# A change to a kernel

A Trainium2 kernel in Tile for eight cores. Each change is traced through the code before it is run; then its result is given, and at the end why.

## The reference

~~~python
import numpy as np
import jax
import jax.numpy as jnp
def _softmax(x, axis=-1):
    return jax.nn.softmax(x, axis=axis)
def _gelu(x):
    return jax.nn.gelu(x, approximate=True)
def _silu(x):
    return jax.nn.silu(x)
def _sigmoid(x):
    return jax.nn.sigmoid(x)
def _layernorm(x, axis=-1, eps=1e-05):
    m = jnp.mean(x, axis=axis, keepdims=True)
    v = jnp.var(x, axis=axis, keepdims=True)
    return (x - m) / jnp.sqrt(v + eps)
def _scatter_add(tgt, idx, src, axis=0):
    return tgt.at[idx].add(src)
def _segment_sum(src, seg, n):
    return jax.ops.segment_sum(src, seg, n)
kernel_name = 'mk_seq_postln_d1_jaxref_r2_ef2616'
def setup_float32(seed: int=0):
    np.random.seed(seed)
    _w = jnp.asarray
    def _L0_attn_setup():
        import jax, jax.numpy as jnp
        import numpy as np
        B, N, D = (4, 2048, 512)
        H, M = (16, 128)
        DH = D // H
        def _feature_map(t, omega):
            t_omega = jnp.einsum('bhnd,dm->bhnm', t, omega)
            norm_sq = 0.5 * jnp.sum(t * t, axis=-1, keepdims=True)
            return jnp.exp(t_omega - norm_sq)
        key = jax.random.key(0)
        ks = jax.random.split(key, 6)
        x = jax.random.normal(ks[0], (B, N, D), dtype=jnp.float32)
        Wqkv = jax.random.normal(ks[1], (D, 3 * D), dtype=jnp.float32) * 0.02
        bqkv = jnp.zeros((3 * D,), dtype=jnp.float32)
        Wout = jax.random.normal(ks[2], (D, D), dtype=jnp.float32) * 0.02
        bout = jnp.zeros((D,), dtype=jnp.float32)
        omega = jax.random.normal(ks[3], (DH, M), dtype=jnp.float32)
        return {'x': x, 'Wqkv': Wqkv, 'bqkv': bqkv, 'Wout': Wout, 'bout': bout, 'omega': omega}
    _L0_attn_in = _L0_attn_setup()
    def _L0_ffn_setup():
        import jax, jax.numpy as jnp
        import numpy as np
        R = 64
        key = jax.random.key(0)
        k1, k2, k3 = jax.random.split(key, 3)
        B, S, D_IN, D_OUT = (8, 2048, 512, 512)
        x = jax.random.normal(k1, (B, S, D_IN), dtype=jnp.float32)
        weight = jax.random.normal(k2, (D_OUT, D_IN), dtype=jnp.float32) * (1.0 / np.sqrt(D_IN))
        disha = jax.random.normal(k3, (R, D_OUT), dtype=jnp.float32) * 0.01
        return {'x': x, 'weight': weight, 'disha': disha}
    _L0_ffn_in = _L0_ffn_setup()
    _d = {'L0_attn_x': _L0_attn_in['x'], 'L0_attn_Wqkv': _L0_attn_in['Wqkv'], 'L0_attn_bqkv': _L0_attn_in['bqkv'], 'L0_attn_Wout': _L0_attn_in['Wout'], 'L0_attn_bout': _L0_attn_in['bout'], 'L0_attn_omega': _L0_attn_in['omega'], 'L0_ffn_weight': _L0_ffn_in['weight'], 'L0_ffn_disha': _L0_ffn_in['disha']}
    _x0 = _d['L0_attn_x']
    _d['L0_attn_x'] = jax.random.normal(jax.random.fold_in(jax.random.key(0), 1), (8, 2048, 512), dtype=_x0.dtype)
    del _x0
    return _d
def reference_float32(L0_attn_x, L0_attn_Wqkv, L0_attn_bqkv, L0_attn_Wout, L0_attn_bout, L0_attn_omega, L0_ffn_weight, L0_ffn_disha):
    def _L0_attn_ref(x, Wqkv, bqkv, Wout, bout, omega):
        import jax, jax.numpy as jnp
        import numpy as np
        B, N, D = (4, 2048, 512)
        H, M = (16, 128)
        DH = D // H
        def _feature_map(t, omega):
            t_omega = jnp.einsum('bhnd,dm->bhnm', t, omega)
            norm_sq = 0.5 * jnp.sum(t * t, axis=-1, keepdims=True)
            return jnp.exp(t_omega - norm_sq)
        b, n, d = x.shape
        qkv = x @ Wqkv + bqkv
        q, k, v = jnp.split(qkv, 3, axis=-1)
        def to_heads(t):
            return t.reshape(b, n, H, DH).transpose(0, 2, 1, 3)
        q, k, v = (to_heads(q), to_heads(k), to_heads(v))
        q_prime = _feature_map(q, omega)
        k_prime = _feature_map(k, omega)
        k_sum = jnp.sum(k_prime, axis=2)
        denominator = jnp.einsum('bhnm,bhm->bhn', q_prime, k_sum)[..., None]
        k_v = jnp.einsum('bhnm,bhnd->bhmd', k_prime, v)
        numerator = jnp.einsum('bhnm,bhmd->bhnd', q_prime, k_v)
        out = numerator / (denominator + 1e-06)
        out = out.transpose(0, 2, 1, 3).reshape(b, n, d)
        return out @ Wout + bout
    def _L0_ffn_ref(x, weight, disha):
        import jax, jax.numpy as jnp
        import numpy as np
        R = 64
        result = jnp.einsum('bsd,od->bso', x, weight)
        r = disha.shape[0]
        pooled = x.reshape(*x.shape[:-1], x.shape[-1] // r, r).sum(axis=-2)
        return result + pooled @ disha
    x = L0_attn_x
    x = _layernorm(x + _L0_attn_ref(x, L0_attn_Wqkv, L0_attn_bqkv, L0_attn_Wout, L0_attn_bout, L0_attn_omega), axis=-1)
    x = _layernorm(x + _L0_ffn_ref(x, L0_ffn_weight, L0_ffn_disha), axis=-1)
    return x
_drawn_inputs = setup_float32
def setup_float32(seed=0):
    import zlib
    import numpy as np
    out = dict(_drawn_inputs(seed))
    spreads = {'L0_attn_bqkv': (0.0, 0.1), 'L0_attn_bout': (0.0, 0.1)}
    factors = {}
    for name, (base, spread) in spreads.items():
        noise = np.random.default_rng([zlib.crc32(name.encode()), seed]).standard_normal(out[name].shape)
        drawn = base * np.exp(spread * noise) if base else spread * noise
        out[name] = jnp.asarray(drawn.astype(out[name].dtype))
    for name, factor in factors.items():
        out[name] = (out[name] * factor).astype(out[name].dtype)
    return out
def setup_inputs():
    return {k: jnp.asarray(v).astype(jnp.bfloat16) for k, v in setup_float32(0).items()}
def reference(**inputs):
    out = reference_float32(**{k: v.astype(jnp.float32) for k, v in inputs.items()})
    return jax.tree.map(lambda v: v.astype(jnp.bfloat16), out)
~~~

## The kernel

This version passes the check below.

~~~python
import ml_dtypes
import numpy as np
import concourse.bass as bass
import concourse.tile as tile
from concourse import mybir
from concourse.libnrt import (
    PhysicalAddress,
    get_dma_mask_from_physical,
    logical_to_physical_core_id,
)
BF = mybir.dt.bfloat16
F32 = mybir.dt.float32
ACTF = mybir.ActivationFunctionType
ALU = mybir.AluOpType
ET = mybir.EngineType
N = 2048
D = 512
H = 16
M = 128
C = 512
NCH = N // C
T = 128
NT = N // T
NC2 = NT // 2
NB_T = 8
NB_KP = 5
LN_EPS = 1e-5
ATT_EPS = 1e-6
def input_shard_spec():
    return {"L0_attn_x": (("core_a", "core_b", "hbm"), None, None)}
def kernel(tc, ins, outs):
    nc = tc.nc
    x = ins["L0_attn_x"][0]
    Wqkv = ins["L0_attn_Wqkv"]
    bqkv = ins["L0_attn_bqkv"]
    Wout = ins["L0_attn_Wout"]
    bout = ins["L0_attn_bout"]
    omega = ins["L0_attn_omega"]
    ffw = ins["L0_ffn_weight"]
    disha = ins["L0_ffn_disha"]
    out = outs[0]
    mm = nc.tensor.matmul
    V, S, G = nc.vector, nc.scalar, nc.gpsimd
    with (
        tc.tile_pool(name="const", bufs=1) as cp,
        tc.tile_pool(name="work", bufs=2) as wp,
        tc.tile_pool(name="psum", bufs=1, space=bass.MemoryType.PSUM) as pp,
        tc.tile_pool(name="recv", bufs=1) as rp,
    ):
        p1cm = tc.tile_pool(name="ph1", bufs=1)
        p1 = p1cm.__enter__()
        recv = [rp.tile([128, 7, 2, D], BF, name=f"recv{c}") for c in range(NC2 - 1)]
        warm = p1.tile([128, D], BF, name="warm")
        V.memset(warm[:], 0.0)
        xT = cp.tile([128, 4, N], BF, name="xT")
        wk = p1.tile([128, 4, D], BF, name="wk")
        wv = p1.tile([128, 4, D], BF, name="wv")
        wq = cp.tile([128, 4, D], BF, name="wq")
        wo = cp.tile([128, 4, D], BF, name="wo")
        om = cp.tile([128, M], BF, name="om")
        brow = cp.tile([12, 128], BF, name="brow")
        brow2 = cp.tile([4, 128], BF, name="brow2")
        bvb = cp.tile([128, H, 32], BF, name="bvb")
        dsh2 = p1.tile([128, D], BF, name="dsh2")
        wT = p1.tile([128, 4, D], BF, name="wT")
        ident = cp.tile([128, 128], BF, name="ident")
        eye = nc.inline_tensor(np.eye(128, dtype=ml_dtypes.bfloat16), name="eye")
        wview = Wqkv.rearrange("(k p) n -> p k n", p=128)
        G.dma_start(out=brow[:], in_=bqkv.rearrange("(a p) -> a p", p=128))
        G.dma_start(out=ident[:], in_=eye[:, :])
        nc.scalar.dma_start(out=wk[:, :, 0:256], in_=wview[:, :, D : D + 256])
        for k0 in (0, 2):
            nc.sync.dma_start_transpose(
                out=xT[:, k0 : k0 + 2, 0:C], in_=x[0:C, k0 * 128 : (k0 + 2) * 128]
            )
        nc.scalar.dma_start(
            out=om[:], in_=omega[:, :].unsqueeze(0).to_broadcast([4, 32, M])
        )
        nc.scalar.dma_start(out=wk[:, :, 256:D], in_=wview[:, :, D + 256 : 2 * D])
        G.dma_start(out=brow2[:], in_=bout.rearrange("(a p) -> a p", p=128))
        nc.scalar.dma_start(out=wv[:], in_=wview[:, :, 2 * D : 3 * D])
        nc.scalar.dma_start(
            out=bvb[:].rearrange("p h d -> p (h d)"),
            in_=bqkv[2 * D : 3 * D].partition_broadcast(128),
        )
        S.preload_act_table_set("natural_log_exp_and_others")
        for t0 in range(C, N, C):
            nc.sync.dma_start_transpose(out=xT[:, :, t0 : t0 + C], in_=x[t0 : t0 + C, :])
        nc.sync.dma_start_transpose(out=wT[:], in_=ffw[:, :])
        nc.sync.dma_start(out=dsh2[0:64, :], in_=disha[:, :])
        nc.sync.dma_start(out=dsh2[64:128, :], in_=disha[:, :])
        nc.sync.dma_start(out=wq[:], in_=wview[:, :, 0:D])
        nc.sync.dma_start(out=wo[:], in_=Wout.rearrange("(k p) n -> p k n", p=128))
        neghalf = cp.tile([128, M], BF, name="neghalf")
        onesm = cp.tile([128, 128], BF, name="onesm")
        V.memset(neghalf[:], -0.5)
        V.memset(onesm[:], 1.0 / D)
        c0e = cp.tile([128, 2], F32, name="c0e")
        V.memset(c0e[:, 0:1], 0.0)
        G.memset(c0e[:, 1:2], LN_EPS)
        vaug = [p1.tile([128, 4, H, 33], BF, name=f"vaug{i}") for i in range(2)]
        for i in range(2):
            V.memset(vaug[i][:, :, :, 32:33], 1.0)
        bcol = cp.tile([128, 16], F32, name="bcol")
        kvk = cp.tile([128, H, 33], BF, name="kvk")
        w3 = cp.tile([128, 4, D], BF, name="w3")
        def psmm(name):
            return pp.tile([128, D], F32, name=name, tag="mm", bufs=2)
        ndt = pp.tile([128, 2, D], F32, name="ndt")
        order = {ET.PE, ET.Activation, ET.DVE, ET.Pool}
        cm = tc.manual_schedule(engines=order)
        cm.__enter__()
        BQ, BK, BO = 0, 4, 12
        def kproj_mm(c, g):
            ps = psmm("ps_k")
            for k in range(4):
                mm(
                    ps[:],
                    lhsT=wk[:, k, g * 128 : (g + 1) * 128],
                    rhs=xT[:, k, c * C : (c + 1) * C],
                    start=k == 0,
                    stop=k == 3,
                )
            return ps
        def kproj_ev(g, ps):
            tT = wp.tile([128, C], BF, name="kT", tag="tT", bufs=NB_T)
            tsq = wp.tile([128, C], BF, name="ksq", tag="tsq", bufs=NB_T)
            V.tensor_scalar(
                out=tT[:], in0=ps[:], scalar1=bcol[:, BK + g : BK + g + 1],
                scalar2=None, op0=ALU.add,
            )
            V.tensor_mul(tsq[:], tT[:], tT[:])
            return tT, tsq
        def kproj(c, g):
            return kproj_ev(g, kproj_mm(c, g))
        def vproj(c, t):
            ps = psmm("ps_v")
            tok = slice(c * C + t * 128, c * C + (t + 1) * 128)
            for k in range(4):
                mm(ps[:], lhsT=xT[:, k, tok], rhs=wv[:, k, :], start=k == 0, stop=k == 3)
            V.tensor_add(
                vaug[c % 2][:, t, :, 0:32],
                ps[:].rearrange("p (h d) -> p h d", d=32),
                bvb[:],
            )
        def phis():
            return [
                pp.tile([128, 2, C], F32, name=f"phi{i}", tag=f"phi{i}", bufs=1)
                for i in range(2)
            ]
        def kphi(tT, tsq):
            ph = phis()
            for t in range(4):
                tok = slice(t * 128, (t + 1) * 128)
                for p, (src, w) in enumerate(((tT, om), (tsq, neghalf))):
                    for h in range(4):
                        r = slice(32 * h, 32 * h + 32)
                        mm(
                            ph[h // 2][:, h % 2, tok],
                            lhsT=src[r, tok],
                            rhs=w[r, :],
                            start=(t == 0 and p == 0),
                            stop=(t == 3 and p == 1),
                            skip_group_check=True,
                        )
            kp = wp.tile([128, 4, C], BF, name="kp", tag="kp", bufs=NB_KP)
            for i in range(2):
                S.activation(kp[:, 2 * i : 2 * i + 2, :], ph[i][:], ACTF.Exp)
            return kp
        kvps = [
            ndt[:, i, 0:264].rearrange("p (h d) -> p h d", d=33) for i in range(2)
        ]
        kvseen = [0, 0]
        def kvacc(c, g, t, kp):
            for h in range(4):
                hd = 4 * g + h
                b = hd // 8
                kvseen[b] += 1
                mm(
                    kvps[b][:, hd % 8, :],
                    lhsT=kp[:, h, t * 128 : (t + 1) * 128],
                    rhs=vaug[c % 2][:, t, hd, :],
                    start=kvseen[b] == 1,
                    stop=kvseen[b] == 8 * 16,
                    skip_group_check=True,
                )
        def w3prep():
            w1 = p1.tile([128, 4, D], F32, name="w1")
            w1b = wT
            rm = p1.tile([128, 4], F32, name="rm")
            for k in range(4):
                G.tensor_tensor(out=w1[:, k, :], in0=wT[:, k, :], in1=dsh2[:], op=ALU.add)
                blk = w1[:, k, k * 128 : (k + 1) * 128]
                G.tensor_tensor(out=blk, in0=blk, in1=ident[:], op=ALU.add)
            yield
            for k in range(4):
                S.activation(
                    w1b[:, k, :], w1[:, k, :], ACTF.Copy, scale=1.0 / D,
                    accum_out=rm[:, k : k + 1],
                )
                if k % 2:
                    yield
            for k in range(4):
                G.tensor_scalar(
                    out=w1[:, k, :], in0=w1[:, k, :], scalar1=rm[:, k : k + 1],
                    scalar2=None, op0=ALU.subtract,
                )
                G.tensor_copy(w1b[:, k, :], w1[:, k, :])
            for _ in range(4):
                yield
            ps = psmm("ps_cm")
            for k in range(4):
                mm(ps[:], lhsT=onesm[:], rhs=w1b[:, k, :], start=k == 0, stop=k == 3)
            cmean = p1.tile([128, D], F32, name="cmean")
            V.tensor_copy(cmean[:], ps[:])
            for k in range(4):
                G.tensor_sub(w3[:, k, :], w1[:, k, :], cmean[:])
            yield
        qts, qlate = {}, []
        zst, zs, e4s, osb, attns = {}, {}, {}, {}, {}
        pend = []
        def qproj(c, g, later=False):
            ps = psmm("ps_q")
            for k in range(4):
                mm(
                    ps[:],
                    lhsT=wq[:, k, g * 128 : (g + 1) * 128],
                    rhs=xT[:, k, c * C : (c + 1) * C],
                    start=k == 0,
                    stop=k == 3,
                )
            if later:
                qlate.append((c, g, ps))
            else:
                qproj_ev(c, g, ps)
        def qproj_ev(c, g, ps):
            qsquare(*qbias(c, g, ps))
        def qbias(c, g, ps):
            tT = wp.tile([128, C], BF, name="qT", tag="tT", bufs=NB_T)
            V.tensor_scalar(
                out=tT[:], in0=ps[:], scalar1=bcol[:, BQ + g : BQ + g + 1],
                scalar2=None, op0=ALU.add,
            )
            return c, g, tT
        def qsquare(c, g, tT):
            tsq = wp.tile([128, C], BF, name="qsq", tag="tsq", bufs=NB_T)
            V.tensor_mul(tsq[:], tT[:], tT[:])
            qts[(c, g)] = (tT, tsq)
        def add_bout(c, k, eng):
            xc = xT[:, k, c * C : (c + 1) * C]
            eng.tensor_scalar(
                out=xc, in0=xc, scalar1=bcol[:, BO + k : BO + k + 1],
                scalar2=None, op0=ALU.add,
            )
        def qphi(s):
            return qphi_exp(qphi_mm(s))
        def qphi_mm(s):
            ph = phis()
            tok = slice(s % 4 * T, s % 4 * T + T)
            for p, w in enumerate((om, neghalf)):
                for g in range(4):
                    src = qts[(s // 4, g)][p]
                    for h in range(4):
                        r = slice(32 * h, 32 * h + 32)
                        mm(
                            ph[h // 2][:, h % 2, g * T : (g + 1) * T],
                            lhsT=w[r, :],
                            rhs=src[r, tok],
                            start=p == 0 and g == 0,
                            stop=p == 1 and g == 3,
                            skip_group_check=True,
                        )
            return ph
        def qphi_exp(ph):
            qp = wp.tile([128, 4, 4 * T], BF, name="qp", tag="kp", bufs=NB_KP)
            for i in range(2):
                S.activation(qp[:, 2 * i : 2 * i + 2, :], ph[i][:], ACTF.Exp)
            return qp
        def numden(qp):
            for g in range(4):
                for h in range(4):
                    lo = (4 * (g % 2) + h) * 33
                    mm(
                        ndt[:, g // 2, lo : lo + 33],
                        lhsT=qp[:, h, g * T : (g + 1) * T],
                        rhs=kvk[:, 4 * g + h, :],
                        start=True,
                        stop=True,
                        skip_group_check=True,
                    )
        def attn_mul(mid=()):
            nv = ndt[:, :, 0:264].rearrange("p i (h d) -> p i h d", d=33)
            rec = p2.tile([128, 2, 8, 1], F32, name="rec", tag="rec", bufs=2)
            at = p2.tile([128, 2, 8, 32], BF, name="at", tag="at", bufs=2)
            V.tensor_scalar(
                out=rec[:], in0=nv[:, :, :, 32:33], scalar1=ATT_EPS, scalar2=None,
                op0=ALU.add,
            )
            for a in mid:
                scale(*a)
            V.reciprocal(rec[:], rec[:])
            V.tensor_mul(at[:], nv[:, :, :, 0:32], rec[:].to_broadcast([128, 2, 8, 32]))
            return at
        def attn_tr(s, at, eng):
            attn_tr_mm(at)
            attn_cp(s, eng)
        def attn_tr_mm(at):
            for i in range(2):
                for q in range(2):
                    lo = 264 + 64 * q
                    nc.tensor.transpose(
                        ndt[:, i, lo : lo + 64].bitcast(BF),
                        at[:, i, 4 * q : 4 * q + 4, :].rearrange("p h d -> p (h d)"),
                        ident[:],
                    )
        def attn_cp(s, eng):
            attns[s] = p2.tile([128, 2, 2, T], BF, name="attn", tag="attn", bufs=2)
            src = ndt[:, :, 264:392].bitcast(BF).rearrange("p i (q n) -> p i q n", q=2)
            if eng is S:
                S.copy(attns[s][:], src)
            else:
                V.tensor_copy(attns[s][:], src)
        def wout(s):
            wout_part(s, psmm("ps_y"), 0, 4)
        def wout_part(s, ps, lo, hi):
            if lo == 0:
                zst[s] = (
                    p2.tile([128, 4, T], BF, name="zT", tag="zT", bufs=3),
                    p2.tile([128, 4, T], BF, name="zq", tag="zq", bufs=3),
                )
            for do in range(lo, hi):
                for k in range(4):
                    mm(
                        ps[:, (do - lo) * T : (do - lo + 1) * T],
                        lhsT=wo[:, k, do * 128 : (do + 1) * 128],
                        rhs=attns[s][:, k // 2, k % 2, :],
                        start=k == 0,
                        stop=k == 3,
                    )
            V.tensor_add(
                zst[s][0][:, lo:hi, :],
                ps[:, 0 : (hi - lo) * T].rearrange("p (k n) -> p k n", n=T),
                xT[:, lo:hi, s * T : (s + 1) * T],
            )
        def zsq(s, eng, lo=0, hi=4):
            z, zq = (t[:, lo:hi, :] for t in zst[s])
            if eng is S:
                S.activation(zq, z, ACTF.Square)
            else:
                eng.tensor_tensor(out=zq, in0=z, in1=z, op=ALU.mult)
        def presum(s, pairs):
            zh = p2.tile([128, 2, T], BF, name="zh", tag="zh", bufs=1)
            zf = p2.tile([128, 1, T], BF, name="zf", tag="zf", bufs=2)
            z, zq = zst[s]
            G.tensor_tensor(out=zh[:], in0=z[:, 0:2, :], in1=z[:, 2:4, :], op=ALU.add)
            G.tensor_tensor(
                out=zf[:], in0=zh[:, 0:1, :], in1=zh[:, 1:2, :], op=ALU.add
            )
            zs[s] = [zf, zq]
            if pairs:
                zs[s][1] = p2.tile([128, 2, T], BF, name="zp", tag="zp", bufs=2)
                G.tensor_tensor(
                    out=zs[s][1][:], in0=zq[:, 0:2, :], in1=zq[:, 2:4, :], op=ALU.add
                )
        def zsum(s, j, st):
            z = zs.get(s, zst[s])[j]
            kn = z.shape[1]
            for k in range(kn):
                mm(
                    st,
                    lhsT=z[:, k, :],
                    rhs=onesm[:, 0:1],
                    start=k == 0,
                    stop=k == kn - 1,
                    skip_group_check=True,
                )
        def var1(s, st):
            sts = p2.tile([128, 2], F32, name="sts", tag="sts", bufs=2)
            V.tensor_add(sts[:], st, c0e[:])
            msq = p2.tile([128, 1], F32, name="msq", tag="msq", bufs=2)
            V.scalar_tensor_tensor(
                out=msq[:], in0=sts[:, 0:1], scalar=-LN_EPS, in1=sts[:, 0:1],
                op0=ALU.mult, op1=ALU.mult,
            )
            e4s[s] = p2.tile([128, 1], F32, name="e4", tag="e4", bufs=4)
            V.scalar_tensor_tensor(
                out=e4s[s][:], in0=sts[:, 1:2], scalar=LN_EPS, in1=msq[:],
                op0=ALU.mult, op1=ALU.add,
            )
        def var1_psum(s, m, sq):
            t = p2.tile([128, 1], F32, name="t", tag="t", bufs=2)
            V.tensor_scalar(
                out=t[:], in0=m, scalar1=m, scalar2=LN_EPS, op0=ALU.mult, op1=ALU.subtract
            )
            e4s[s] = p2.tile([128, 1], F32, name="e4", tag="e4", bufs=4)
            V.tensor_scalar(
                out=e4s[s][:], in0=sq, scalar1=t[:], scalar2=LN_EPS,
                op0=ALU.subtract, op1=ALU.mult,
            )
        def ffn(s, ps=None, between=None, before=2):
            osb[s] = p2.tile([128, D], BF, name="osb", tag="osb", bufs=6)
            if ps is None:
                ps = psmm("ps_u")[:]
            for k in range(4):
                if k == before and between:
                    between()
                mm(
                    ps,
                    lhsT=zst[s][0][:, k, :],
                    rhs=w3[:, k, :],
                    start=k == 0,
                    stop=k == 3,
                )
            return ps
        def squares(s, u):
            junk = p2.tile([128, D], BF, name="junk", tag="junk", bufs=1)
            ss = p2.tile([128, 1], F32, name="ss", tag="ss", bufs=4)
            S.activation(junk[:], u, ACTF.Square, accum_out=ss[:])
            return ss
        def rstd(s, ss):
            lr = p2.tile([128, 1], F32, name="lr", tag="lr", bufs=4)
            rs = p2.tile([128, 1], F32, name="rs", tag="rs", bufs=4)
            S.activation(lr[:], ss[:], ACTF.Ln, bias=e4s[s][:], scale=1.0 / D)
            S.activation(rs[:], lr[:], ACTF.Exp, scale=-0.5)
            return rs
        def scale(s, u, rs, eng=V):
            if eng is S:
                S.activation(osb[s][:], u, ACTF.Copy, scale=rs[:])
            else:
                V.tensor_scalar(
                    out=osb[s][:], in0=u, scalar1=rs[:], scalar2=None, op0=ALU.mult
                )
            ship(s // 2, s % 2)
        steps = [(c, g) for c in range(NCH) for g in range(4)]
        prep = w3prep()
        psw = psmm("warm_up")
        for _ in range(9):
            mm(psw[:], lhsT=warm[:, 0:128], rhs=warm[:], start=True, stop=True)
        bps = ndt[:, 0, 0:8].bitcast(BF)
        nc.tensor.transpose(bps[:, 0:12], brow[:], ident[0:12, 0:12])
        V.tensor_copy(bcol[:, 0:12], bps[:, 0:12])
        ps0 = kproj_mm(0, 0)
        kts = [kproj_ev(0, ps0), kproj(0, 1)]
        nc.tensor.transpose(bps[:, 12:16], brow2[:], ident[0:4, 0:4])
        V.tensor_copy(bcol[:, 12:16], bps[:, 12:16])
        kts.append(kproj(0, 2))
        kps = {}
        todo = []
        for s, (c, g) in enumerate(steps):
            kps[s] = kphi(*kts.pop(0))
            if s + 3 < 16:
                kts.append(kproj(*steps[s + 3]))
            else:
                qproj(0, s - 13 if s < 15 else 3)
            if s == 15:
                vproj(c, g)
            for a in todo:
                kvacc(*a)
            if s + 1 < 16:
                vproj(c, g)
            todo = [(c, g, t, kps[s]) for t in range(g + 1)]
            todo += [(c, j, g, kps[s - g + j]) for j in range(g)]
            if s >= 4:
                next(prep, None)
            if s == 14:
                qproj(0, 2)
        for _ in prep:
            pass
        qps = {0: qphi(0)}
        for a in todo:
            kvacc(*a)
        for b in range(2):
            V.tensor_copy(kvk[:, 8 * b : 8 * b + 8, :], kvps[b][:])
        for k in range(4):
            add_bout(0, k, G)
        qproj(1, 0, later=True)
        p1cm.__exit__(None, None, None)
        p2cm = tc.tile_pool(name="ph2", bufs=2, reuse_waits="tile")
        p2 = p2cm.__enter__()
        recv.append(p2.tile([128, 7, 2, D], BF, name="recv_last", bufs=1))
        coll = tc.collective(
            replica_groups=[list(range(8))],
            shared_outs=[r[:] for r in recv],
            sems=4 * NC2,
        )
        cc = coll.__enter__()
        entered = []
        def ship(c, t):
            near, far = cc.sems[4 * c + 2 * t], cc.sems[4 * c + 2 * t + 1]
            tok = (2 * c + t) * T
            rows = out[:, tok : tok + 128, :].rearrange("b p d -> p b d")
            for arm in tc.SwitchCoreId([ET.Pool, ET.SP], n=256):
                base = arm.logical - arm.logical % 8
                node = arm.node_id_4 & 1
                r = arm.logical % 8
                def phys(lg):
                    return logical_to_physical_core_id(lg, node, trn_type="TRN2")
                root = phys(base)
                masks = [
                    get_dma_mask_from_physical(phys(base + i), root) for i in range(1, 8)
                ]
                if r == 0:
                    if not entered:
                        cc.wait_entry_barrier(synchronizes=[recv[0][:]])
                    G.dma_start(out=rows[:, 0, :], in_=osb[2 * c + t][:])
                    for sem, lo, hi in ((near, 0, 3), (far, 3, 7)):
                        cc.wait_inc(
                            sem,
                            sum(bin(m).count("1") for m in masks[lo:hi]),
                            acquire=[recv[c][:, lo:hi, t, :]],
                        )
                        nc.sync.dma_start(
                            out=rows[:, 1 + lo : 1 + hi, :], in_=recv[c][:, lo:hi, t, :]
                        )
                else:
                    pa = PhysicalAddress.from_phys(root, node_id=arm.node_id_4)
                    cc.remote_dma(
                        recv[c][:, r - 1, t, :],
                        osb[2 * c + t][:],
                        remote_sem=near if r < 4 else far,
                        pid=pa.pnc,
                        routing_id=pa.rid,
                        dma_engine_mask=masks[r - 1],
                    )
            entered.append(1)
        qplan = {
            0: (1, 1), 1: (1, 3), 2: (2, 0), 3: (2, 1), 4: (2, 2), 5: (2, 3),
            6: (3, 0), 7: (3, 1), 8: (3, 2), 9: (3, 3),
        }
        bplan = {}
        for c, s0 in ((1, 2), (2, 6)):
            bplan[s0] = [(c, 0, V)]
            bplan[s0 + 1] = [(c, 1, V), (c, 3, V)]
            bplan[s0 + 2] = [(c, 2, V)]
        for k in range(4):
            bplan[9 + k] = [(3, k, G)]
        st = ndt[:, 0, 392:394]
        late = []
        for s in range(NT - 2):
            heavy = s in qplan
            numden(qps.pop(s))
            at = attn_mul(() if heavy else late)
            qs = [qbias(*a) for a in qlate]
            qlate.clear()
            if heavy:
                for a in late:
                    scale(*a)
            late = []
            qps[s + 1] = qphi(s + 1)
            f, w = s - 2, s - 1
            if s == 0:
                qproj(*qplan[0])
            if f >= 0:
                ps = ffn(f)
                V.tensor_copy(osb[f][:], ps)
            if heavy:
                for a in qs:
                    qsquare(*a)
            if s == 1:
                wout(w)
            attn_tr_mm(at)
            if f >= 0:
                for j in range(2):
                    zsum(f, j, st[:, j : j + 1])
            attn_cp(s, S if heavy else V)
            if s == 0:
                qproj(1, 2, later=True)
            if f >= 0:
                var1(f, st)
                late = [(f, osb[f][:], rstd(f, squares(f, osb[f][:])))]
            if not heavy:
                for a in qs:
                    qsquare(*a)
            if s > 1:
                if s < NT - 3:
                    wout(w)
                else:
                    for i in range(2):
                        wout_part(w, psmm("ps_y"), 2 * i, 2 * i + 2)
            if s > 0 and heavy:
                qproj(*qplan[s], later=True)
            if w >= 0:
                if s < NT - 3:
                    zsq(w, S)
                    presum(w, heavy)
                else:
                    for i in range(2):
                        zsq(w, G, 2 * i, 2 * i + 2)
            for a in bplan.get(s, ()):
                add_bout(*a)
        a, b, d, e = range(NT - 4, NT)
        qp = qphi(e)
        numden(qps.pop(d))
        scale(*late.pop())
        at = attn_mul()
        ua = ffn(a)
        pw = psmm("ps_y")
        for j in range(2):
            zsum(a, j, pw[:, 256 + j : 257 + j])
        attn_tr_mm(at)
        ss = squares(a, ua)
        var1(a, pw[:, 256:258])
        attn_cp(d, V)
        scale(a, ua, rstd(a, ss), S)
        pa, pb = phis()
        wout_part(b, pw, 0, 2)
        wout_part(b, pa[:, 0, :], 2, 4)
        zsq(b, S)
        numden(qp)
        at = attn_mul()
        ub = ffn(b, pb[:, 0, :], lambda: zsum(b, 0, pw[:, 256:257]), 3)
        zsum(b, 1, pw[:, 257:258])
        ss = squares(b, ub)
        var1_psum(b, pw[:, 256:257], pw[:, 257:258])
        scale(b, ub, rstd(b, ss), S)
        for i in range(2):
            wout_part(d, psmm("ps_y"), 2 * i, 2 * i + 2)
        attn_tr_mm(at)
        attn_cp(e, V)
        zsq(d, V)
        ud = ffn(d, pa[:, 0, :], lambda: zsum(d, 0, pb[:, 1, 0:1]))
        zsum(d, 1, pb[:, 1, 1:2])
        ss = squares(d, ud)
        var1_psum(d, pb[:, 1, 0:1], pb[:, 1, 1:2])
        scale(d, ud, rstd(d, ss), S)
        for i in range(2):
            wout_part(e, psmm("ps_y"), 2 * i, 2 * i + 2)
        zsq(e, V)
        ue = ffn(e, pb[:, 0, :], lambda: zsum(e, 0, st[:, 0:1]))
        zsum(e, 1, pa[:, 1, 0:1])
        ss = squares(e, ue)
        var1_psum(e, st[:, 0:1], pa[:, 1, 0:1])
        scale(e, ue, rstd(e, ss))
        coll.__exit__(None, None, None)
        cm.__exit__(None, None, None)
        p2cm.__exit__(None, None, None)
~~~

## The check

Each version is built for the chip and then run in the instruction-level simulator with its race detector on. The run must end, and the outputs must be finite and agree with the reference within bounds. A version can fail by a data race, a semaphore race, a deadlock, NaN or inf, wrong values, a read of memory that it has not written, or a refusal by the build. The simulator fills memory that was never written with NaN and refuses most reads of bytes that still belong to an earlier tile. Tile gives a tile its slot at its first write; tiles of one tag take their slots in the order in which the code first writes them, while other ready work may be reordered; a deadlock over slots is found when the kernel is built. The race detector takes semaphore waits and drains, with what follows from them, as order. Queue order serves between TensorE's matmuls and transposes, except in the row-tile case below; on another engine it does not order a compute instruction's write after an earlier compute instruction's read, whatever the distance. It also counts as data races, when nothing orders them, two engines on one PSUM bank and 32-partition quadrant, reads included; two matmuls from different row tiles of one tiling mode into one bank and quadrant; and two Pool instructions in which different Q7 cores both read or both write the same 16 partitions, the cores being counted from each operand's start partition. A wait on an engine's compute instruction covers its earlier compute instructions. Most reads of SBUF or PSUM bytes last written under another tensor's name are refused, padding included.

## Change 1, to the kernel above

~~~diff
--- before.py
+++ after.py
@@ -539,10 +539,17 @@
         for s in range(NT - 2):
             heavy = s in qplan
             numden(qps.pop(s))
-            at = attn_mul(() if heavy else late)
-            qs = [qbias(*a) for a in qlate]
+            after = heavy or len(qlate) > 0
+            if heavy:
+                at = attn_mul()
+                qs = [qbias(*a) for a in qlate]
+            else:
+                qs = [qbias(*a) for a in qlate]
+                at = attn_mul(() if after else late)
+                for a in qs:
+                    qsquare(*a)
             qlate.clear()
-            if heavy:
+            if after:
                 for a in late:
                     scale(*a)
             late = []
@@ -568,9 +575,6 @@
             if f >= 0:
                 var1(f, st)
                 late = [(f, osb[f][:], rstd(f, squares(f, osb[f][:])))]
-            if not heavy:
-                for a in qs:
-                    qsquare(*a)
             if s > 1:
                 if s < NT - 3:
                     wout(w)
@@ -613,23 +617,23 @@
         ss = squares(b, ub)
         var1_psum(b, pw[:, 256:257], pw[:, 257:258])
         scale(b, ub, rstd(b, ss), S)
-        for i in range(2):
-            wout_part(d, psmm("ps_y"), 2 * i, 2 * i + 2)
+        wout_part(d, psmm("ps_y"), 0, 2)
+        wout_part(d, pa[:, 1, :], 2, 4)
         attn_tr_mm(at)
         attn_cp(e, V)
         zsq(d, V)
-        ud = ffn(d, pa[:, 0, :], lambda: zsum(d, 0, pb[:, 1, 0:1]))
-        zsum(d, 1, pb[:, 1, 1:2])
+        ud = ffn(d, None, lambda: zsum(d, 0, pa[:, 0, 256:257]))
+        zsum(d, 1, pa[:, 0, 257:258])
         ss = squares(d, ud)
-        var1_psum(d, pb[:, 1, 0:1], pb[:, 1, 1:2])
+        var1_psum(d, pa[:, 0, 256:257], pa[:, 0, 257:258])
         scale(d, ud, rstd(d, ss), S)
-        for i in range(2):
-            wout_part(e, psmm("ps_y"), 2 * i, 2 * i + 2)
+        wout_part(e, psmm("ps_y"), 0, 2)
+        wout_part(e, pb[:, 1, :], 2, 4)
         zsq(e, V)
-        ue = ffn(e, pb[:, 0, :], lambda: zsum(e, 0, st[:, 0:1]))
-        zsum(e, 1, pa[:, 1, 0:1])
+        ue = ffn(e, pa[:, 1, :], lambda: zsum(e, 0, st[:, 0:1]))
+        zsum(e, 1, pb[:, 0, 0:1])
         ss = squares(e, ue)
-        var1_psum(e, st[:, 0:1], pa[:, 1, 0:1])
+        var1_psum(e, st[:, 0:1], pb[:, 0, 0:1])
         scale(e, ue, rstd(e, ss))
         coll.__exit__(None, None, None)
         cm.__exit__(None, None, None)
~~~

### Trace

1. The hunks in order.
 - Loop head: `after = heavy or len(qlate) > 0`. In a non-heavy trip `qbias` moves before `attn_mul` and `qsquare` right behind it. Late scales run inside `attn_mul` only when `qlate` is empty. Tags touched include tT, tsq, mm, rec, at, osb.
 - Loop middle: the `if not heavy` squares are removed.
 - Tail, tile d: the second half of wout moves from an mm slot to `pa[:, 1, :]`. The ffn output moves from `pa[:, 0, :]` to a fresh mm slot. The sums move from `pb[:, 1, 0:2]` to `pa[:, 0, 256:258]`.
 - Tail, tile e: the second half of wout moves to `pb[:, 1, :]`. ffn moves to `pa[:, 1, :]`, and the second sum moves to `pb[:, 0, 0:1]`.

2. Loop head, trips 0 to 9. `qplan` has keys 0..9, so `heavy` is true. Old order: `attn_mul(())`, `qbias`, clear, late scales. New order: `attn_mul()`, `qbias`, clear, and late scales because `after` is true. The squares still run in the later `if heavy` block. These trips emit the same instructions in the same order.

3. Trip 10. Which entries are in `qlate`? Trip 9 ran `qproj(*qplan[9], later=True)`, giving (3, 3, ps), so `after` is true. DVE now issues qbias(3,3), the rec add, the reciprocal, the at multiply, the square and then scale of f=7. Could qbias wait for something behind it? Its `ps_q` was written by PE at the end of trip 9, before numden(10) in PE order, and those matmuls read only wq and xT, their mm slot being freed by an earlier DVE read. No cycle arises. `at` needs numden(10), which needs qps[10] from trip 9. That exp is on ScalarE, ahead of all trip 10 work.

4. Is a square lost or doubled? In trip 10 the new branch runs `for a in qs: qsquare(*a)` once, the heavy block is skipped, and the removed block is gone. `qts[(3, 3)]` is set in trip 10. Its first reader is qphi(12), called in trip 11 with `s // 4` = 3. It is in time, one trip early.

5. Do the earlier square's slots free up? Tag tsq has 8 buffers, and (3,3) comes eight after (1,3), whose last reader is qphi(7) in trip 6. The same holds for tT. The square in trip 10 no longer follows qphi(11) in program order, but qphi(11) reads only (2, g) tiles, which occupy other slots. The slot wait is already met.

6. Late scale at trip 10: `scale(7, ...)` calls `ship(3, 1)`. It moves behind reciprocal and multiply, but no Pool work stands between its old and new place, so ship order is unchanged. The trip-10 list is used once, since the `attn_mul` argument is `()`. In trips 11, 12 and 13 `qlate` is empty, `after` is false, `attn_mul(late)` scales 8, 9 and 10 and the later block is skipped. The `late` list of trip 13 (f=11) goes to the tail's `scale(*late.pop())`. Each tile ships once. Tags lr, rs, ss and e4 have four buffers with at most about two live. `rs` of f=7 is read before that of f=8 is written.

7. The tail's PSUM map. There are two mm banks (X, Y), phi0 and phi1 with two banks each, and ndt with two, so 8 banks and no growth. With a,b,d,e = 12..15: `ua` takes X and `pw` takes Y. `pa` and `pb` are the phi tiles following qphi(15). Their slots wait for the two Exp reads of `qp`, which precede everything on ScalarE here.

8. Tile d wout. `psmm("ps_y")` takes X, whose tile `ua` is last read by `scale(a, ua, ..., S)`. That needs var1(a) on DVE and the sums on PE, all earlier. The second half writes `pa[:, 1, :]` columns 0..255 with lo=2, hi=4: `(do - lo) * T` gives 0 and 128. Each group is `start=k == 0`, and the two groups are sequential. This bank has not been touched under `pa`, and every read column, 0:256, is written first. The add into zT has one PSUM input and one SBUF input, which is legal.

9. Tile d ffn. `ps is None`, so `psmm("ps_u")[:]` takes Y, freed by the last reader of `pw`, var1_psum(b). On DVE that read is before the adds of d. PE's ffn(d) waits for it, and it waits on nothing later: its inputs are zsum(b,0) and zsum(b,1), already issued on PE. No slot deadlock.

10. Is the open ffn group harmed by `between`? At k=2 zsum(d,0) writes `pa[:, 0, 256:257]`, in the phi0 first bank, while the ffn group lies in Y. The Trainium skill's PSUM page says a `first_mm` clears bits over the whole bank and quadrants written, so only pa bank 0 loses bits. That bank held columns 0:256 of wout_part(b), whose groups are closed and whose data stays; it was read by the add before ffn(b). zsum(d,1) at column 257 begins after zsum(d,0) has closed and clears only bits, so column 256 keeps its finished sum.

11. var1_psum(d) reads columns 256 and 257. The first instruction has in0=m and scalar1=m, one tensor and one pointer; the second has a single PSUM tensor. Does another engine use pa bank 0 then? ScalarE reads ud in Y, and PE next writes X and pb bank 1. Nothing collides. PE's writes against DVE's earlier add read of bank 0 are in one tensor, where the dependency tracking orders same-bank pairs.

12. Tile e wout. The next mm tile replaces d's `ps_y` in X, read by its add; `ud` stays in Y while ScalarE uses it. The second half goes to `pb[:, 1, :]`. The sums of d, which used to live there, have moved, so no unread value is overwritten.

13. Tile e ffn writes `pa[:, 1, :]`, all 512 columns. d's half there was read by d's add before zsq(d). During that group zsum(e,0) goes to `st`, ndt bank 0, a different bank. ndt's readers, attn_mul and attn_cp(e), are earlier. zsum(e,1) writes `pb[:, 0, 0:1]`, overlapping `ub`. Is `ub` still wanted? squares(b) and scale(b) on ScalarE read it, both before e's work; PE must wait for scale(b), a cross-engine WAR on one tile, which is tracked. That scale depends only on earlier instructions.

14. Final reads: var1_psum(e, st, pb col 0) touches ndt bank 0 and pb bank 0; squares(e) on ScalarE reads pa bank 1. DVE's `scale(e, ue, rs)` reads pa bank 1 only after squares, through rs. No two engines overlap in a bank. Is `pa[:, 0, 256:258]` overwritten before use? ffn(e) is in bank 1, so no.

15. DVE order of same-engine reuse: the tail has no new in-place buffer. attn for e takes attns[13]'s slot, whose wout has passed. zq and zT, with 3 buffers, keep their old sequence.

16. Weighing: all arithmetic is the same, each sum is read after its closed group, and each relocated region has its earlier readers issued first. The riskiest new access is zsum(e,1) on `pb[:, 0, 0:1]` over `ub`, closed by `scale(b, ub, rstd(b, ss), S)` standing earlier in the same tile's history. Next is `ps_u` for d in Y, closed by var1_psum(b). The forecast is a pass.

Verdict before the run: it passes the check (chance of passing: 92 in 100).

### Result

The version passed the check.

## Why change 1 passed

A near version gave wrong values:

~~~text
AssertionError: relative error 2.500305e-01 > 2e-2
assert 0.25003053239522866 < 0.02
~~~

From that version to this one:

~~~diff
--- before.py
+++ after.py
@@ -540,5 +540,5 @@
             heavy = s in qplan
             numden(qps.pop(s))
-            after = heavy or qlate
+            after = heavy or len(qlate) > 0
             if heavy:
                 at = attn_mul()
@@ -623,16 +623,16 @@
         attn_cp(e, V)
         zsq(d, V)
-        ud = ffn(d, None, lambda: zsum(d, 0, pb[:, 1, 0:1]))
-        zsum(d, 1, pb[:, 1, 1:2])
+        ud = ffn(d, None, lambda: zsum(d, 0, pa[:, 0, 256:257]))
+        zsum(d, 1, pa[:, 0, 257:258])
         ss = squares(d, ud)
-        var1_psum(d, pb[:, 1, 0:1], pb[:, 1, 1:2])
+        var1_psum(d, pa[:, 0, 256:257], pa[:, 0, 257:258])
         scale(d, ud, rstd(d, ss), S)
         wout_part(e, psmm("ps_y"), 0, 2)
-        wout_part(e, pa[:, 0, :], 2, 4)
+        wout_part(e, pb[:, 1, :], 2, 4)
         zsq(e, V)
-        ue = ffn(e, pb[:, 0, :], lambda: zsum(e, 0, st[:, 0:1]))
-        zsum(e, 1, pa[:, 1, 0:1])
+        ue = ffn(e, pa[:, 1, :], lambda: zsum(e, 0, st[:, 0:1]))
+        zsum(e, 1, pb[:, 0, 0:1])
         ss = squares(e, ue)
-        var1_psum(e, st[:, 0:1], pa[:, 1, 0:1])
+        var1_psum(e, st[:, 0:1], pb[:, 0, 0:1])
         scale(e, ue, rstd(e, ss))
         coll.__exit__(None, None, None)
~~~

The most fragile place is trip 10. There `qlate` still holds (3, 3), so `attn_mul(() if after else late)` passes an empty tuple, and the scale of tile 7 rests only on the later `if after:`. Between the two stands `qlate.clear()`. In the passing version, `after = heavy or len(qlate) > 0` stores a boolean taken before the clear, so both tests agree and tile 7 is scaled and shipped once.

The near version wrote `after = heavy or qlate`. With `heavy` false, that makes `after` the list itself. It is truthy when `attn_mul` is called and empty after `qlate.clear()`, so neither place runs `scale(7, ...)`, `late = []` discards the entry, and `ship(3, 1)` is never emitted. One of 16 token tiles per batch is absent. If those rows read as zero and the measure is a root-sum-square ratio (both likely, not printed), the error is the square root of 1/16, or 0.25, against the reported 2.500305e-01.

In trips 0 to 9 `after` is True. In trips 11 to 13 `qlate` is empty from the start, so among the loop's trips only trip 10 could differ. The tail lines of the two versions also differ, in the PSUM regions used for d and e. In both, each region's earlier readers are issued before it is rewritten, so the values are the same and the fault does not lie there. The deciding rule is Python aliasing, and it comes from the code.

The trace in hindsight. The forecast was right. Steps 3 and 6 decided it: `after` is true in trip 10, the empty argument is paired with the later scale, and "Each tile ships once". The trace did not remark that the value must survive `qlate.clear()`, but its conclusion holds for the boolean. The tile numbers recount correctly: f=7 in trip 10, 8 to 10 in trips 11 to 13, and 11 in the tail. The passing run settles the doubts about slot waits and the relocated PSUM regions for the checker; a chip run is not run.

To carry over. When a change moves work under a flag tested both before and after a list is cleared, check whether the flag holds a boolean or the list itself. Then count that each tile is scaled and shipped exactly once, in the trip where the branches switch.
